# Vision transformer encoder with selective-scan fusion of text tokens

A Trainium2 kernel in raw Bass, and a series of changes to it. Each change is traced through the code, then its result is given.

The kernel embeds image patches, runs `DEPTH` transformer layers and then fuses text tokens through a scan, in successive blocks. Work is cut into units of two images, and in the layer block the tensor, scalar and vector engines all walk one sequence of steps given by `layers`, `begin` and `ticks`. Within a round the attention of one unit is mixed with the preparation of the next unit and the tail of the one before it. gpsimd splits queries and keys into three bf16 parts in `parts`, and sync copies them into `stack` in `NLD` pieces per unit. Inside the layer block, order between engines comes from semaphores; most target counts for a unit and step are worked out by `V` with a head start of `CREDIT` units, and those for the copies into `stack` by `VD` without one.

## The inputs

The reference program's inputs, by name, type and shape:

~~~text
x: float32 [64, 3, 224, 224]
txt: float32 [64, 32, 128]
L0_tok_conv_w: float32 [768, 128]
L0_tok_conv_b: float32 [128]
L0_tok_cls_token: float32 [1, 1, 128]
L0_tok_pos_embed: float32 [1, 197, 128]
L0_tok_ln1_w: float32 [4, 128]
L0_tok_ln1_b: float32 [4, 128]
L0_tok_qkv_w: float32 [4, 128, 384]
L0_tok_qkv_b: float32 [4, 384]
L0_tok_proj_w: float32 [4, 128, 128]
L0_tok_proj_b: float32 [4, 128]
L0_tok_ln2_w: float32 [4, 128]
L0_tok_ln2_b: float32 [4, 128]
L0_tok_fc1_w: float32 [4, 128, 256]
L0_tok_fc1_b: float32 [4, 256]
L0_tok_fc2_w: float32 [4, 256, 128]
L0_tok_fc2_b: float32 [4, 128]
L0_tok_norm_w: float32 [128]
L0_tok_norm_b: float32 [128]
L0_attn_ln_g: float32 [128]
L0_attn_ln_b: float32 [128]
L0_attn_W_proj: float32 [128, 256]
L0_attn_conv_w: float32 [128, 1, 4]
L0_attn_conv_b: float32 [128]
L0_attn_W_x: float32 [128, 64]
L0_attn_W_dt: float32 [32, 128]
L0_attn_b_dt: float32 [128]
L0_attn_A_log: float32 [128, 16]
L0_attn_D: float32 [128]
L0_ffn_W1: float32 [128, 128]
L0_ffn_b1: float32 [128]
L0_ffn_W2: float32 [128, 128]
L0_ffn_b2: float32 [128]
~~~

## The kernel

This version passes the check below. Parts that the changes do not touch are left out, as marked.

~~~python
from contextlib import ExitStack
import concourse.bass as bass
from concourse import mybir
F32 = mybir.dt.float32
BF16 = mybir.dt.bfloat16
ACT = mybir.ActivationFunctionType
ALU = mybir.AluOpType
AX = mybir.AxisListType
P = 128
ARENA = 33500
CREDIT = 3
def shift(u, d):
    q, par, lq = u
    n = par + d
    return (q + n // 2, n % 2, lq + n // 2)
def V(u, k=1, j=0):
    q, par = u[:2]
    return q * (2 * k) + ((par + CREDIT) * k + j + 1)
def VD(u, n):
    return u[0] * (16 * n) + 16 * n
def early_fusion(nc, x, txt, conv_w, conv_b, cls_token, pos_embed, ln1_w, ln1_b, qkv_w, qkv_b,
                 proj_w, proj_b, ln2_w, ln2_b, fc1_w, fc1_b, fc2_w, fc2_b, norm_w, norm_b,
                 m_ln_g, m_ln_b, m_W_proj, m_conv_w, m_conv_b, m_W_x, m_W_dt, m_b_dt, m_A_log, m_D,
                 f_W1, f_b1, f_W2, f_b2, out, scratch, debug=None):
    B, CH, IMG, _ = x.shape
    D = conv_w.shape[1]
    DEPTH = ln1_w.shape[0]
    NT = pos_embed.shape[1]
    PS = 16
    G = IMG // PS
    NP = G * G
    HEADS, HD = 8, D // 8
    HG = 4
    T2 = 2 * NT
    UNITS = B // 2
    PAIRS = UNITS // 2
    TXT = txt.shape[1]
    S = NT + TXT
    S2 = 2 * S
    NS = m_A_log.shape[1]
    RANK = m_W_dt.shape[0]
    TAPS = m_conv_w.shape[2]
    EPS = 1e-5
    KT = (P, NT - P)
    SCALE = HD ** -0.5
    with ExitStack() as ctx:
        def sb(name, shape, dt=F32):
            return ctx.enter_context(nc.sbuf_tensor(name, shape, dt))
        sems = {}
        def sem(name):
            if name not in sems:
                sems[name] = ctx.enter_context(nc.semaphore(name))
            return sems[name]
        def passed(eng):
            eng.sem_inc(sem("s_passed"), 1)
        ps = ctx.enter_context(nc.psum_tensor("ps", [P, 8, 512], F32))
# ... lines 57 to 84 left out
        def hu(u):
            _, par, lq = u
            return h[:, bass.ds(lq * (2 * T2) + par * T2, T2)]
        XW = G * IMG
# ... lines 89 to 102 left out
        NXL = 2 * 2 * CH
        with nc.Block() as block:
# ... lines 105 to 120 left out
            def _(sp):
# ... lines 122 to 130 left out
                def load(u):
                    q, par = u
                    for half in range(2):
                        for c in range(CH):
                            for b in range(2):
                                r = (half * CH + c) * PS
                                src = x[bass.ds(q * 4 + (par * 2 + b), 1), c].rearrange(
                                    "b (g i) w -> i (b g) w", i=PS)[:, :, 8 * half:]
                                dst = patches[r:r + PS, par, b].rearrange(
                                    "p (g w) -> p g w", w=IMG)[:, :, 0:IMG - 8 * half]
                                sp.dma_start(dst, src).then_inc(s_xl[par], 16)
                load((0, 0))
                load((0, 1))
                with sp.Fori(1, PAIRS) as q:
                    for par in range(2):
                        sp.wait_ge(s_emb, q * 2 + (par - 1))
                        passed(sp)
                        load((q, par))
            @block.tensor
# ... lines 150 to 164 left out
            def _(dve):
                dve.wait_ge(s_posT, 1)
                dve.tensor_scalar(posb[:, 1:NT], ps[:, 0, 1:NT], convb_col, None, ALU.add).then_inc(s_pose, 1)
                dve.tensor_scalar(h3[:, :, 0:1], cls_col.rearrange("p (a b) -> p a b", b=1).broadcast_to((P, B, 1)),
                                  ps[:, 0, 0:1], None, ALU.add).then_inc(s_hemb, 1)
                dve.wait_ge(s_pose, 1)
                with dve.Fori(0, PAIRS) as q:
                    for par in range(2):
                        dve.wait_ge(s_emb, q * 2 + (par + 1))
                        dst = h[:, bass.ds(q * (2 * T2) + par * T2, T2)].rearrange("p (b n) -> p b n", n=NT)
                        dve.tensor_tensor(dst[:, :, 1:NT],
                                          ps[:, 2 + par, 0:2 * NP].rearrange("p (b n) -> p b n", n=NP),
                                          posb[:, 1:NT].rearrange("p (a n) -> p a n", a=1).broadcast_to((P, 2, NP)),
                                          ALU.add).then_inc(s_hemb, 1)
        if debug == "embed":
            s_dbg = sem("s_dbg")
            with nc.Block() as block:
                @block.sync
                def _(sp):
                    sp.dma_start(out, h[:, :]).then_inc(s_dbg, 16)
                    sp.wait_ge(s_dbg, 16)
            return
        at[0] = 0
        stack = carve(2, 2, HEADS * T2, dt=BF16)
        vaug = carve(2, 2 * 2 * HEADS * 2 * HD)
        probs = carve(2, 2, HG, NT)
        onorm = carve(2, 2, T2)
# ... lines 192 to 198 left out
        qk32 = carve(2, T2)
        res32 = carve(2, T2)
        parts = carve(3, 2, T2, dt=BF16)
        act = carve(2, T2)
        wqkv_raw = carve(3 * D)
        wqk_perm = carve(2, D)
        bqkv_row = carve(3 * D)
        bqk_perm = carve(2, D)
        wq_f, wk_f, wv_f = carve(D), carve(D), carve(D)
        wproj_pad = carve(2, D)
        wproj_raw = carve(D)
        wfc1_raw = carve(2 * D)
        wfc1_f = carve(2 * D)
        wfc2 = carve(2, D)
        vecs = carve(8)
        bias = carve(8)
        msel = carve(HG, P, dt=BF16)
        L1W, L1B, L2W, L2B, PB, F2B, F1B = 0, 1, 2, 3, 4, 5, 6
        QB, KB, VB, HB, OB = 0, 1, 2, 3, 5
        Q_TERMS = (0, 0, 0, 1, 1, 2)
        K_TERMS = (0, 1, 2, 0, 1, 0)
        NLD = 2 * len(Q_TERMS)
        KROWS = HD * len(Q_TERMS)
        NWL = 4 + 1 + 1 + 1 + 1 + 1 + 1 + 6 + 2
        vau = [vaug[:, p_, :].rearrange("p (b t h c) -> p b t h c", b=2, t=2, h=HEADS) for p_ in range(2)]
        for n_ in ("p_centered p_squared p_vared p_logged p_rstd p_normed p_qk_mm p_v_mm p_qk_out p_v_out "
                   "p_hi p_res p_mid p_lo t_projected t_added t_centered t_squared t_vared t_logged t_rstd "
                   "t_normed t_fc1 t_gelu t_fc2 t_done").split():
            sem(n_)
        for n_ in "a_scores a_max a_hi a_res a_mid a_lo a_mT a_mrows a_keys a_exp a_pv a_sums a_logsum a_rsum a_out".split():
            sem(n_)
        STEPS = 4
        PER = {"a_scores": 8, "a_max": 8, "a_keys": 8, "a_exp": 8}
        W = {n_: PER.get(n_, STEPS) if n_[:2] == "a_" else 1 for n_ in sems if n_[:2] in ("p_", "t_", "a_")}
        def credit(eng, names):
            for n_ in names.split():
                eng.sem_inc(sems[n_], CREDIT * W[n_])
        def done(eng, name, u, j=0):
            eng.wait_ge(sems[name], V(u, W[name], j))
        s_stacked = [sem("s_stacked0"), sem("s_stacked1")]
        s_wld = sem("s_wld")
        s_fold = sem("s_fold")
        s_bmm = sem("s_bmm")
        s_bias = sem("s_bias")
        s_zero = sem("s_zero")
        s_ones = sem("s_ones")
        s_sel = sem("s_sel")
        FOLDS, BMMS, BIASES = 8, 2, 4
        def ticks(prep, tail):
            chain = (["p_center", "p_var", "p_qk", "p_v"] if prep else []) + (
                ["t_proj", "t_center", "t_var", "t_fc1", "t_fc2"] if tail else [])
            def link(i=STEPS):
                if chain and (prep or i > 0):
                    yield chain.pop(0), 0, 0, 0
            for i in range(STEPS):
                ahead = (0, i + 1) if i + 1 < STEPS else (1, 0) if prep else None
                behind = (0, i - 1) if i > 0 else (-1, STEPS - 1) if tail else None
                if ahead:
                    yield "scores", *ahead, 0
                yield "keys", 0, i, 0
                yield from link(i)
                if ahead:
                    yield "scores", *ahead, 1
                    yield "max", *ahead, 0
                yield "keys", 0, i, 1
                yield from link(i)
                if behind:
                    yield "values", *behind, 0
                if ahead:
                    yield "mrow", *ahead, 0
                if i % 2 == 1:
                    yield from link()
            yield from ((c, 0, 0, 0) for c in chain)
        def begin():
            yield "scores", 0, 0, 0
            yield "scores", 0, 0, 1
            yield "max", 0, 0, 0
            yield "mrow", 0, 0, 0
        def layers(eng, fold, rnd, chain_only, run=lambda u, steps: None, at_block=lambda: None):
            with eng.Fori(0, DEPTH) as L:
                base = L * PAIRS
                fold(L)
                first, last = (base, 0, 0), (base + (PAIRS - 1), 1, PAIRS - 1)
                chain_only(first, "prep")
                run(first, begin())
                rnd(first, prep=True, tail=False)
                with eng.Fori(0, PAIRS - 1) as it:
                    at_block()
                    rnd((base + it, 1, it), prep=True, tail=True)
                    rnd((base + it + 1, 0, it + 1), prep=True, tail=True)
                at_block()
                rnd(last, prep=False, tail=True)
                run(last, (("values", 0, STEPS - 1, 0),))
                chain_only(last, "tail")
        PREP = ("p_center", "p_var", "p_qk", "p_v")
        TAIL = ("t_proj", "t_center", "t_var", "t_fc1", "t_fc2")
        with nc.Block() as block:
            @block.sync
            def _(sp):
                def fold(L):
                    sp.wait_ge(s_zero, 5)
                    done(sp, "t_done", (L * PAIRS - 1, 1, 0))
                    pw = proj_w[bass.ds(L, 1)].rearrange("a (g i d) n -> (a i) d g n", g=2, i=HG)
                    for i in range(HG):
                        sp.dma_start(wproj_pad[32 * i:32 * i + HD], pw[i]).then_inc(s_wld, 16)
                    sp.dma_start(wqkv_raw, qkv_w[bass.ds(L, 1)].rearrange("a k n -> (a k) n")).then_inc(s_wld, 16)
                    sp.dma_start(bqkv_row[0:1], qkv_b[bass.ds(L, 1)]).then_inc(s_wld, 16)
                    sp.dma_start(wproj_raw, proj_w[bass.ds(L, 1)].rearrange("a k n -> (a k) n")).then_inc(s_wld, 16)
                    sp.dma_start(wfc1_raw, fc1_w[bass.ds(L, 1)].rearrange("a k n -> (a k) n")).then_inc(s_wld, 16)
                    f2 = fc2_w[bass.ds(L, 1)].rearrange("a (c k) n -> (a c) k n", c=2)
                    for c in range(2):
                        sp.dma_start(wfc2[:, c, :], f2[c]).then_inc(s_wld, 16)
                    for col, v in ((L1W, ln1_w), (L1B, ln1_b), (L2W, ln2_w), (L2B, ln2_b), (PB, proj_b), (F2B, fc2_b)):
                        sp.dma_start(vecs[:, col:col + 1], v[bass.ds(L, 1)].rearrange("a d -> d a")).then_inc(s_wld, 16)
                    f1b = fc1_b[bass.ds(L, 1)].rearrange("a (c d) -> c d a", c=2)
                    for c in range(2):
                        sp.dma_start(vecs[:, F1B + c:F1B + c + 1], f1b[c]).then_inc(s_wld, 16)
                def move(u):
                    par = u[1]
                    done(sp, "p_lo", u)
                    done(sp, "a_keys", shift(u, -2), 7)
                    passed(sp)
                    for side, terms in ((0, Q_TERMS), (1, K_TERMS)):
                        for t, part in enumerate(terms):
                            dst = stack[t * HD:(t + 1) * HD, par, side, :].rearrange("d (h n) -> d h n", h=HEADS)
                            sp.dma_start(dst, parts[:, part, side, :]).then_inc(s_stacked[par], 16)
                def chain_only(u, what):
                    if what == "prep":
                        move(u)
                def rnd(u, prep, tail):
                    if prep:
                        move(shift(u, 1))
                layers(sp, fold, rnd, chain_only)
                sp.wait_ge(s_stacked[0], VD((DEPTH * PAIRS - 1, 0, 0), NLD))
                sp.wait_ge(s_stacked[1], VD((DEPTH * PAIRS - 1, 1, 0), NLD))
            @block.gpsimd
            def _(pool):
                credit(pool, "p_hi p_res p_mid p_lo")
                pool.memset(vaug, 1.0).then_inc(s_ones, 1)
                pool.memset(msel, 0.0).then_inc(s_sel, 1)
                pool.wait_ge(s_sel, 1)
                for part in range(3):
                    pool.affine_select(out=msel, in_=msel, compare_op=ALU.not_equal, fill=1.0,
                                       base=-HG * part, pattern=[[-1, HG], [0, P]],
                                       channel_multiplier=1).then_inc(s_sel, 1)
                    pool.wait_ge(s_sel, part + 2)
                def split(u):
                    par = u[1]
                    done(pool, "p_qk_out", u)
                    pu = shift(u, -1)
                    pool.wait_ge(s_stacked[pu[1]], VD(pu, NLD))
                    passed(pool)
                    pool.tensor_scalar(parts[:, 0], qk32, 1.0, 0.0, ALU.mult, ALU.add).then_inc(sems["p_hi"], 1)
                    done(pool, "p_hi", u)
                    pool.tensor_tensor(res32, qk32, parts[:, 0], ALU.subtract).then_inc(sems["p_res"], 1)
                    done(pool, "p_res", u)
                    passed(pool)
                    pool.tensor_scalar(parts[:, 1], res32, 1.0, 0.0, ALU.mult, ALU.add).then_inc(sems["p_mid"], 1)
                    done(pool, "p_mid", u)
                    pool.tensor_tensor(parts[:, 2], res32, parts[:, 1], ALU.subtract).then_inc(sems["p_lo"], 1)
                def chain_only(u, what):
                    if what == "prep":
                        split(u)
                def rnd(u, prep, tail):
                    if prep:
                        split(shift(u, 1))
                layers(pool, lambda L: None, rnd, chain_only)
            @block.tensor
            def _(pe):
                credit(pe, "p_centered p_vared p_qk_mm p_v_mm t_projected t_centered t_vared t_fc1 t_fc2 "
                           "a_scores a_mT a_keys a_pv")
                pe.wait_ge(s_sel, 4)
                pe.wait_ge(s_ones, 1)
                pe.wait_ge(s_zero, 5)
                def fold(L):
                    pe.wait_ge(s_fold, L * FOLDS + FOLDS)
                    for col, w, b, ln in ((QB, wqk_perm[:, 0], bqk_perm[:, 0], L1B), (KB, wqk_perm[:, 1], bqk_perm[:, 1], L1B),
                                          (VB, wqkv_raw[:, 2 * D:3 * D], bqkv_row[:, 2 * D:3 * D], L1B),
                                          (HB, wfc1_raw[:, 0:D], None, L2B), (HB + 1, wfc1_raw[:, D:2 * D], None, L2B)):
                        last = pe.matmul(ps[:, 5, col:col + 1], w, vecs[:, ln:ln + 1], start=True, stop=b is None)
                        if b is not None:
                            last = pe.matmul(ps[:, 5, col:col + 1], b, e0[:, :], start=False, stop=True)
                    last.then_inc(s_bmm, 1)
                    pe.wait_ge(s_bias, L * BIASES + 3)
                    pe.matmul(ps[:, 6, 0:1], wproj_raw, bias[:, VB:VB + 1], start=True, stop=True).then_inc(s_bmm, 1)
                def chain(name, u, after):
                    par = u[1]
                    if name == "p_center":
                        done(pe, "t_done", shift(u, -3))
                        done(pe, "p_qk_out", shift(u, -1))
                        done(pe, "p_v_out", shift(u, -1))
                        if after is not None:
                            done(pe, "t_done", after)
                        pe.matmul(ps[:, 5, 0:T2], center[:, :], hu(u), start=True, stop=True).then_inc(sems["p_centered"], 1)
# ... lines 393 to 406 left out
                    elif name == "t_proj":
                        done(pe, "p_v_out", after)
                        done(pe, "p_qk_out", after)
                        done(pe, "t_done", shift(u, -1))
                        done(pe, "a_out", u, STEPS - 1)
                        for g in range(2):
                            last = pe.matmul(ps[:, 5, 0:T2], wproj_pad[:, g, :], onorm[:, par, g, :], start=(g == 0), stop=(g == 1))
# ... lines 414 to 430 left out
                def attend(name, u, i, t):
# ... lines 432 to 436 left out
                    if name == "scores":
                        if i == 0 and t == 0:
                            pe.wait_ge(s_stacked[par], VD(u, NLD))
                        done(pe, "a_max", u, 2 * i + t - 1)
                        for hh in range(HG):
# ... lines 442 to 452 left out
                    elif name == "keys":
# ... lines 454 to 456 left out
                        for hh in range(HG):
# ... lines 458 to 460 left out
                            last = pe.matmul(o, msel[:, hh, 0:KT[t]], mrows[:, ap, 0:NT], start=False, stop=True)
                        last.then_inc(sems["a_keys"], 1)
                    elif name == "values":
                        done(pe, "a_exp", u, 2 * i + 1)
# ... lines 465 to 470 left out
                def chain_only(u, what):
                    for name in (PREP if what == "prep" else TAIL):
                        chain(name, u, shift(u, -1) if what == "prep" else u)
                def run(u, steps):
                    for name, d, i, t in steps:
                        attend(name, shift(u, d), i, t)
                def rnd(u, prep, tail):
                    for name, d, i, t in ticks(prep, tail):
                        if name in PREP:
                            chain(name, shift(u, 1), None)
                        elif name in TAIL:
                            chain(name, shift(u, -1), shift(u, 1) if prep else u)
                        else:
                            attend(name, shift(u, d), i, t)
                layers(pe, fold, rnd, chain_only, run)
            @block.scalar
            def _(sc):
                credit(sc, "p_squared p_logged p_rstd p_qk_out t_squared t_logged t_rstd t_gelu "
                           "a_exp a_logsum a_rsum")
                def fold(L):
                    exp_ln_tables()
                    sc.wait_ge(s_bias, L * BIASES + BIASES)
                def exp_ln_tables():
                    sc.preload_act_table_set("natural_log_exp_and_others")
                def rstd(pre, u):
                    done(sc, pre + "_vared", u)
                    sc.activation(rs, ps[:, 6, 0:T2], ACT.Ln, bias=eps_col[:, :]).then_inc(sems[pre + "_logged"], 1)
                    done(sc, pre + "_logged", u)
                    sc.activation(rs, rs, ACT.Exp, scale=-0.5).then_inc(sems[pre + "_rstd"], 1)
# ... lines 500 to 516 left out
                def attend(name, u, i, t):
                    ap = i % 2
                    if name == "keys":
                        done(sc, "a_keys", u, 2 * i + t)
                        done(sc, "a_pv", u, i - 2)
                        sc.activation(probs[0:KT[t], ap, t].rearrange("p (a b) n -> p a (b n)", a=2),
                                      ps[0:KT[t], 2:4, 0:2 * NT], ACT.Exp).then_inc(sems["a_exp"], 1)
                    elif name == "values":
                        done(sc, "a_sums", u, i)
                        done(sc, "a_out", u, i - 2)
# ... lines 527 to 529 left out
                def chain_only(u, what):
                    for name in (PREP if what == "prep" else TAIL):
                        chain(name, u)
                def run(u, steps):
                    for name, d, i, t in steps:
                        attend(name, shift(u, d), i, t)
                def rnd(u, prep, tail):
                    for name, d, i, t in ticks(prep, tail):
                        if name in PREP:
                            chain(name, shift(u, 1))
                        elif name in TAIL:
                            chain(name, shift(u, -1))
                        else:
                            attend(name, shift(u, d), i, t)
                layers(sc, fold, rnd, chain_only, run, exp_ln_tables)
            @block.vector
            def _(dve):
# ... lines 547 to 551 left out
                def fold(L):
                    dve.wait_ge(s_wld, L * (16 * NWL) + 16 * NWL)
                    for s_ in range(2):
                        dve.tensor_copy(wqk_perm[:, s_].rearrange("p (d h) -> p d h", h=HEADS),
                                        wqkv_raw[:, s_ * D:(s_ + 1) * D].rearrange("p (h d) -> p d h", h=HEADS)).then_inc(s_fold, 1)
                        dve.tensor_copy(bqk_perm[:, s_].rearrange("p (d h) -> p d h", h=HEADS),
                                        bqkv_row[:, s_ * D:(s_ + 1) * D].rearrange("p (h d) -> p d h", h=HEADS)).then_inc(s_fold, 1)
                    dve.wait_ge(s_fold, L * FOLDS + 4)
                    for dst, src, ln in ((wq_f, wqk_perm[:, 0], L1W), (wk_f, wqk_perm[:, 1], L1W),
                                         (wv_f, wqkv_raw[:, 2 * D:3 * D], L1W), (wfc1_f, wfc1_raw, L2W)):
                        dve.tensor_scalar(dst, src, vecs[:, ln:ln + 1], None, ALU.mult).then_inc(s_fold, 1)
                    dve.wait_ge(s_bmm, L * BMMS + 1)
                    dve.tensor_scalar(bias[:, QB:QB + 1], ps[:, 5, QB:QB + 1], SCALE, None, ALU.mult).then_inc(s_bias, 1)
                    dve.tensor_copy(bias[:, KB:VB + 1], ps[:, 5, KB:VB + 1]).then_inc(s_bias, 1)
                    dve.tensor_tensor(bias[:, HB:HB + 2], ps[:, 5, HB:HB + 2], vecs[:, F1B:F1B + 2], ALU.add).then_inc(s_bias, 1)
# ... lines 567 to 569 left out
                def chain(name, u):
                    par = u[1]
                    if name == "p_var" or name == "t_var":
                        pre = name[0]
                        done(dve, pre + "_rstd", u)
                        dve.tensor_tensor(y, ps[:, 5, 0:T2], rs, ALU.mult).then_inc(sems[pre + "_normed"], 1)
                    elif name == "p_v":
                        done(dve, "p_v_mm", u)
                        done(dve, "a_pv", shift(u, -2), STEPS - 1)
                        for t in range(2):
                            src = ps[0:KT[t], 5, :].rearrange("p (b t h c) -> p b t h c", b=2, t=2, h=HEADS)[:, :, t]
                            for b in range(2):
                                last = dve.tensor_copy(vau[par][0:KT[t], b, t, :, 0:HD], src[:, b])
                        last.then_inc(sems["p_v_out"], 1)
                    elif name == "t_proj":
                        done(dve, "t_projected", u)
                        dve.scalar_tensor_tensor(hu(u), ps[:, 5, 0:T2], bias[:, OB:OB + 1], hu(u), ALU.add, ALU.add).then_inc(sems["t_added"], 1)
                    elif name == "t_fc2":
                        done(dve, "t_fc2", u)
                        dve.scalar_tensor_tensor(hu(u), ps[:, 5, 0:T2], vecs[:, F2B:F2B + 1], hu(u), ALU.add, ALU.add).then_inc(sems["t_done"], 1)
                def attend(name, u, i, t):
                    par = u[1]
                    b, g = divmod(i, 2)
                    ap = i % 2
                    mp = mparts[:, ap]
                    if name == "scores":
                        done(dve, "a_scores", u, 2 * i + t)
                        dve.tensor_reduce(negmax[0:KT[t], ap, t], ps[0:KT[t], 0:2, 0:2 * NT].rearrange(
                            "p a (b n) -> p a b n", b=2), AX.X, ALU.max, negate=True).then_inc(sems["a_max"], 1)
                    elif name == "max":
                        done(dve, "a_max", u, 2 * i + 1)
                        done(dve, "a_mT", u, i - 2)
                        dve.tensor_copy(mp[:, :, 0:HG], negmax[:, ap]).then_inc(sems["a_hi"], 1)
                        done(dve, "a_hi", u, i)
                        dve.tensor_tensor(negres[:, ap], negmax[:, ap], mp[:, :, 0:HG], ALU.subtract).then_inc(sems["a_res"], 1)
                        done(dve, "a_res", u, i)
                        dve.tensor_copy(mp[:, :, HG:2 * HG], negres[:, ap]).then_inc(sems["a_mid"], 1)
                        done(dve, "a_mid", u, i)
                        dve.tensor_tensor(mp[:, :, 2 * HG:3 * HG], negres[:, ap], mp[:, :, HG:2 * HG], ALU.subtract).then_inc(sems["a_lo"], 1)
                    elif name == "mrow":
                        done(dve, "a_mT", u, i)
                        done(dve, "a_keys", u, 2 * (i - 2) + 1)
                        dve.tensor_copy(mrows[0:32, ap, 0:NT], ps[0:32, 7, 0:NT]).then_inc(sems["a_mrows"], 1)
                    elif name == "values":
                        done(dve, "a_pv", u, i)
                        done(dve, "a_logsum", u, i - 2)
                        passed(dve)
                        dve.stream_shuffle(sums[:, ap], ps[:, 4, 0:NT], [HD + k % HD for k in range(32)]).then_inc(sems["a_sums"], 1)
                        done(dve, "a_rsum", u, i)
                        done(dve, "t_projected", shift(u, -2))
                        dve.tensor_tensor(onorm[:, par, g, b * NT:(b + 1) * NT], ps[:, 4, 0:NT], rsum[:, ap], ALU.mult).then_inc(sems["a_out"], 1)
                def chain_only(u, what):
                    for name in (PREP if what == "prep" else TAIL):
                        chain(name, u)
                def run(u, steps):
                    for name, d, i, t in steps:
                        attend(name, shift(u, d), i, t)
                def rnd(u, prep, tail):
                    for name, d, i, t in ticks(prep, tail):
                        if name in PREP:
                            chain(name, shift(u, 1))
                        elif name in TAIL:
                            chain(name, shift(u, -1))
                        else:
                            attend(name, shift(u, d), i, t)
                layers(dve, fold, rnd, chain_only, run)
        if debug == "layers":
            s_dbg = sem("s_dbg")
            with nc.Block() as block:
                @block.sync
                def _(sp):
                    sp.dma_start(out, h[:, :]).then_inc(s_dbg, 16)
                    sp.wait_ge(s_dbg, 16)
            return
        at[0] = 0
        txt_rows = carve(2, D)
        hc, skip, yn, zz = carve(S2), carve(S2), carve(S2), carve(S2)
        sq3, rs3 = carve(S2), carve(S2)
        PADW = TAPS - 1
        xpad = carve(2, S + 2 * PADW)
        cv = carve(2, S2)
        ex, op, lg = carve(2 * S2), carve(2 * S2), carve(2 * S2)
        lz = carve(S2)
        dbc = carve(2, S2)
        bres = carve(2, S2)
        uu = carve(2, 2, S2)
        delta = carve(2, 2, S2)
        du = carve(2, 2, S2)
# ... lines 658 to 679 left out
        for n_ in ("n_centered n_squared n_vared n_logged n_rstd n_scaled n_normed n_txt n_txt_out "
# ... lines 681 to 685 left out
                   "f_gated f_added f_centered f_squared f_vared f_logged f_rstd f_normed f_mm1 f_gelu f_mm2 f_out f_T f_rows").split():
            sem(n_)
            W[n_] = 2 * TAPS if n_ == "conv_step" else 1
        for n_ in "m_b m_brep m_inp m_c m_decay m_scan m_prod m_sum".split():
            sem(n_)
            W[n_] = NS
        s_txt = [sem("s_txt0"), sem("s_txt1")]
        s_stored = [sem("s_stored0"), sem("s_stored1")]
        s_w3, s_set, s_set2, s_mm3, s_ev3, s_neg = (sem(n_) for n_ in "s_w3 s_set s_set2 s_mm3 s_ev3 s_neg".split())
        PRE = ("n_center", "n_var", "txt", "k_center", "k_var", "g_center", "g_var", "xz", "conv", "z1", "su1", "z2",
               "su2", "z3", "su3", "dbc", "split", "dt", "sd1", "sd2", "sd3", "du")
        POST = ("gate", "f_center", "f_var", "f_1", "f_2", "f_T")
        def ticks3(pre, post):
            chain = (list(POST) if post else []) + (list(PRE) if pre else [])
            yield "start", 0
            for n in range(NS):
                yield "ahead", n + 1
                yield "step", n
                for c in chain[:2]:
                    yield c, 0
                chain = chain[2:]
            assert not chain
        def fusion(eng, rnd, chain_only, at_block=lambda: None):
            first, last = (0, 0, 0), (PAIRS - 1, 1, PAIRS - 1)
            chain_only(first, "pre")
# ... lines 711 to 718 left out
        def images(ap, n=S):
            return ap.rearrange("p (b n) -> p b n", n=n)
        def flat(ap):
            return ap.rearrange("p a n -> p (a n)")
        with nc.Block() as block:
            @block.sync
            def _(sp):
                sp.wait_ge(s_set, 7)
                def put(dst, src):
                    sp.dma_start(dst, src).then_inc(s_w3, 16)
                put(wp_raw, m_W_proj)
                put(wx_pad[:, 0:RANK + 2 * NS], m_W_x)
# ... lines 731 to 740 left out
                def load_txt(u):
                    q, par = u[:2]
                    done(sp, "n_txt", shift(u, -2))
                    src = txt[bass.ds(q * 4 + 2 * par, 2)].rearrange("b n d -> (b n) d")
                    sp.dma_start(txt_rows[0:2 * TXT, par, :], src).then_inc(s_txt[par], 16)
                def store(u):
                    q, par = u[:2]
                    done(sp, "f_rows", u)
                    o = out[bass.ds(q * 4 + 2 * par, 2)].rearrange("b n d -> n b d")
                    r = rows.rearrange("p (b t) d -> p b t d", b=2)
                    sp.dma_start(o[0:P], r[:, :, 0]).then_inc(s_stored[par], 16)
                    sp.dma_start(o[P:S], r[0:S - P, :, 1]).then_inc(s_stored[par], 16)
                def chain_only(u, what):
                    if what == "pre":
                        load_txt(u)
                    else:
                        store(u)
                def rnd(u, pre, post):
                    if pre:
                        load_txt(shift(u, 1))
                    if post:
                        store(shift(u, -1))
# ... lines 763 to 810 left out
                def inputs(u, n):
                    par = u[1]
                    if n == 0:
                        done(pool, "du_out", u)
                    done(pool, "m_brep", u, n)
                    done(pool, "m_scan", u, n - 2)
                    pool.tensor_tensor(flat(inp[:, n % 2]), flat(du[:, par]), flat(brep[:, n % 2]), ALU.mult).then_inc(sems["m_inp"], 1)
                def chain_only(u, what):
                    for name in (PRE if what == "pre" else POST):
                        chain(name, u)
                def rnd(u, pre, post):
                    for name, n in ticks3(pre, post):
                        if name == "start":
                            inputs(u, 0)
                        elif name == "ahead" and n < NS:
                            inputs(u, n)
                        elif name in PRE:
                            chain(name, shift(u, 1))
                fusion(pool, rnd, chain_only)
            @block.tensor
            def _(pe):
# ... lines 832 to 841 left out
                def center_of(src, pre):
                    pe.matmul(ps[:, 6, 0:src.shape[-1]], center[:, :], src, start=True, stop=True).then_inc(sems[pre + "_centered"], 1)
                def var_of(n, pre, u):
                    done(pe, pre + "_squared", u)
                    pe.matmul(ps[:, 7, 0:n], mean[:, :], sq3[:, 0:n], start=True, stop=True).then_inc(sems[pre + "_vared"], 1)
                def chain(name, u, after=None):
                    par = u[1]
                    if name == "n_center":
# ... lines 850 to 906 left out
                def rep_b(u, n):
                    if n == 0:
                        done(pe, "b_lo", u)
                    done(pe, "m_brep", u, n - 1)
                    for k in range(2):
                        last = pe.matmul(ps[:, k, 0:S2], bsel[:, n, :], bcs[:, u[1], k, :], start=True, stop=True)
                    last.then_inc(sems["m_b"], 1)
                def rep_c(u, n):
                    done(pe, "m_prod", u, n - 1)
                    for k in range(2):
                        last = pe.matmul(ps[:, 2 + k, 0:S2], bsel[:, NS + n, :], bcs[:, u[1], k, :], start=True, stop=True)
                    last.then_inc(sems["m_c"], 1)
                def add_up(u, n):
                    par = u[1]
                    if n == 0:
                        done(pe, "f_gated", shift(u, -2))
                        pe.matmul(ps[:, 4 + par, 0:S2], diagD, uu[:, par, 0, :], start=True, stop=False)
                        pe.matmul(ps[:, 4 + par, 0:S2], diagD, uu[:, par, 1, ::-1], start=False, stop=False)
                    done(pe, "m_prod", u, n)
                    pe.matmul(ps[:, 4 + par, 0:S2], ident[:, :], prod[:, n % 2, 0, :], start=False, stop=False)
                    pe.matmul(ps[:, 4 + par, 0:S2], ident[:, :], prod[:, n % 2, 1, ::-1], start=False,
                              stop=(n == NS - 1)).then_inc(sems["m_sum"], 1)
                def chain_only(u, what):
                    for name in (PRE if what == "pre" else POST):
                        chain(name, u, u)
                def rnd(u, pre, post):
                    for name, n in ticks3(pre, post):
                        if name == "start":
                            rep_b(u, 0)
                            rep_c(u, 0)
                        elif name == "ahead":
                            if n < NS:
                                rep_b(u, n)
                        elif name == "step":
                            if n + 1 < NS:
                                rep_c(u, n + 1)
                            add_up(u, n)
                        elif name in PRE:
                            chain(name, shift(u, 1))
                        else:
                            chain(name, shift(u, -1), u)
                fusion(pe, rnd, chain_only)
            @block.scalar
            def _(sc):
# ... lines 951 to 953 left out
                def exp_ln_tables():
                    sc.preload_act_table_set("natural_log_exp_and_others")
# ... lines 956 to 965 left out
                def squared(n, pre, u):
                    done(sc, pre + "_centered", u)
                    sc.activation(sq3[:, 0:n], ps[:, 6, 0:n], ACT.Square).then_inc(sems[pre + "_squared"], 1)
                def rstd(n, pre, u):
                    done(sc, pre + "_vared", u)
                    sc.activation(rs3[:, 0:n], ps[:, 7, 0:n], ACT.Ln, bias=eps_col[:, :]).then_inc(sems[pre + "_logged"], 1)
                    done(sc, pre + "_logged", u)
                    sc.activation(rs3[:, 0:n], rs3[:, 0:n], ACT.Exp, scale=-0.5).then_inc(sems[pre + "_rstd"], 1)
                def exp_neg_abs(dst, src, pre, u):
                    sc.activation(dst, src, ACT.Abs).then_inc(sems[pre + "_abs"], 1)
                    done(sc, pre + "_abs", u)
                    sc.activation(dst, dst, ACT.Exp, scale=-1.0).then_inc(sems[pre + "_exp"], 1)
                def chain(name, u):
                    par = u[1]
# ... lines 980 to 1027 left out
                def rep_b(u, n):
                    done(sc, "m_b", u, n)
                    done(sc, "m_inp", u, n - 2)
                    sc.activation(brep[:, n % 2], ps[:, 0:2, 0:S2], ACT.Copy).then_inc(sems["m_brep"], 1)
                def decays(u, n):
                    par = u[1]
                    if n == 0:
                        done(sc, "sd_out", u)
                    done(sc, "m_scan", u, n - 2)
                    o = decay[:, n % 2].rearrange("p k (b s) -> p (k b) s", b=2)[:, :, 1:S]
                    i = delta[:, par].rearrange("p k (b s) -> p (k b) s", b=2)[:, :, 1:S]
                    sc.activation(o, i, ACT.Exp, scale=amat[:, n:n + 1]).then_inc(sems["m_decay"], 1)
                def chain_only(u, what):
                    for name in (PRE if what == "pre" else POST):
                        chain(name, u)
                def rnd(u, pre, post):
                    for name, n in ticks3(pre, post):
                        if name == "start" or (name == "ahead" and n < NS):
                            rep_b(u, n)
                            decays(u, n)
                        elif name in PRE:
                            chain(name, shift(u, 1))
                        elif name in POST:
                            chain(name, shift(u, -1))
                fusion(sc, rnd, chain_only, exp_ln_tables)
            @block.vector
            def _(dve):
                credit(dve, "n_scaled n_normed n_txt_out k_normed k_res g_normed conv_step su_err su_out sd_err sd_out "
                            "z_arg z_out f_gated f_added f_normed f_out m_scan m_prod")
                dve.wait_ge(s_w3, 16 * 18)
                dve.tensor_scalar(wp_f, wp_raw, mvec[:, LG:LG + 1], None, ALU.mult).then_inc(s_ev3, 1)
                dve.wait_ge(s_set, 7)
                dve.tensor_scalar(diagD, ident[:, :], mvec[:, DV:DV + 1], None, ALU.mult).then_inc(s_ev3, 1)
                dve.wait_ge(s_mm3, 1)
                dve.tensor_copy(bxz, ps[:, 6, 0:2]).then_inc(s_ev3, 1)
# ... lines 1063 to 1076 left out
                def chain(name, u):
                    par = u[1]
                    if name == "n_var":
# ... lines 1080 to 1084 left out
                        done(dve, "n_scaled", u)
                        dve.tensor_scalar(o, o, mvec[:, NB:NB + 1], None, ALU.add).then_inc(sems["n_normed"], 1)
                    elif name == "txt":
                        done(dve, "n_txt", u)
# ... lines 1089 to 1111 left out
                    elif name in ("su3", "sd3"):
# ... lines 1113 to 1117 left out
                        else:
                            done(dve, "m_decay", shift(u, -2), NS - 1)
                            dst = delta[:, par]
                        dve.scalar_tensor_tensor(flat(dst), flat(cv), 0.0, lg, ALU.max, ALU.add).then_inc(sems[pre + "_out"], 1)
                    elif name == "gate":
                        done(dve, "m_sum", u, NS - 1)
# ... lines 1124 to 1129 left out
                def step(u, n):
                    done(dve, "m_inp", u, n)
                    done(dve, "m_decay", u, n)
                    dve.tensor_tensor_scan(flat(state[:, n % 2]), flat(decay[:, n % 2]), flat(inp[:, n % 2]), 0.0,
                                           ALU.mult, ALU.add).then_inc(sems["m_scan"], 1)
                    done(dve, "m_scan", u, n)
                    done(dve, "m_c", u, n)
                    done(dve, "m_sum", u, n - 2)
                    dve.tensor_tensor(prod[:, n % 2], state[:, n % 2], ps[:, 2:4, 0:S2], ALU.mult).then_inc(sems["m_prod"], 1)
                def chain_only(u, what):
                    for name in (PRE if what == "pre" else POST):
                        chain(name, u)
                def rnd(u, pre, post):
                    for name, n in ticks3(pre, post):
                        if name == "step":
                            step(u, n)
                        elif name in PRE:
                            chain(name, shift(u, 1))
                        elif name in POST:
                            chain(name, shift(u, -1))
                fusion(dve, rnd, chain_only)
_INS = ["x", "txt", "L0_tok_conv_w", "L0_tok_conv_b", "L0_tok_cls_token", "L0_tok_pos_embed", "L0_tok_ln1_w",
# ... lines 1152 to 1156 left out
def kernel(**inputs):
# ... lines 1158 to 1162 left out
    for name in _INS:
        a = _np.ascontiguousarray(inputs[name])
        arrays[f"in_{name}"] = a
        args.append(nc.dram_tensor(f"in_{name}", a.shape, mybir.dt.from_np(a.dtype), kind="ExternalInput").ap())
    b, tokens, dim = inputs["x"].shape[0], inputs["L0_tok_pos_embed"].shape[1], inputs["L0_tok_conv_w"].shape[1]
    out = nc.dram_tensor("out_0", (b, tokens + inputs["txt"].shape[1], dim), F32, kind="ExternalOutput").ap()
    scratch = nc.dram_tensor("scratch", (2, 3, 2, dim, 2 * tokens), BF16, kind="Internal").ap()
# ... lines 1170 to 1173 left out
~~~

## The check

Each version is built for the chip and then run in the instruction-level simulator with its race detector on. The run must end, and the outputs must be finite and agree with the reference within bounds. A version can fail by a data race (a PSUM bank conflict among them), a semaphore race, a deadlock, NaN or inf, wrong values, a read of memory that it has not written, or a refusal by the build. The simulator fills memory that was never written with NaN and refuses most reads of bytes that still belong to an earlier tile.

## Change 1, to the kernel above

~~~diff
--- before.py
+++ after.py
@@ -315,13 +315,16 @@
                         sp.dma_start(vecs[:, F1B + c:F1B + c + 1], f1b[c]).then_inc(s_wld, 16)
                 def move(u):
                     par = u[1]
-                    done(sp, "p_lo", u)
-                    done(sp, "a_keys", shift(u, -2), 7)
-                    passed(sp)
-                    for side, terms in ((0, Q_TERMS), (1, K_TERMS)):
-                        for t, part in enumerate(terms):
-                            dst = stack[t * HD:(t + 1) * HD, par, side, :].rearrange("d (h n) -> d h n", h=HEADS)
-                            sp.dma_start(dst, parts[:, part, side, :]).then_inc(s_stacked[par], 16)
+                    for part, name in enumerate(("p_hi", "p_mid", "p_lo")):
+                        done(sp, name, u)
+                        if part == 0:
+                            done(sp, "a_keys", shift(u, -2), 7)
+                        passed(sp)
+                        for side, terms in ((0, Q_TERMS), (1, K_TERMS)):
+                            for t in range(len(terms)):
+                                if terms[t] == part:
+                                    dst = stack[t * HD:(t + 1) * HD, par, side, :].rearrange("d (h n) -> d h n", h=HEADS)
+                                    sp.dma_start(dst, parts[:, part, side, :]).then_inc(s_stacked[par], 16)
                 def chain_only(u, what):
                     if what == "prep":
                         move(u)
~~~

The change makes `move` wait for `p_hi`, `p_mid` and `p_lo` in turn and start, after each wait, the copies into `stack` that read that part. Two things are to be checked: whether each wait covers every byte of `parts` that its copies read, and whether `s_stacked[par]` still gets `NLD` increments of 16 per unit, all behind the `a_keys` wait that frees `stack`.

`split` on gpsimd writes `parts[:, 0]` with the instruction that increments `p_hi`, `parts[:, 1]` with the one for `p_mid` and `parts[:, 2]` with the one for `p_lo`. Under `if terms[t] == part` a copy reads `parts[:, part, side, :]`, and it is issued behind `done(sp, name, u)` for that same part. Each wait therefore covers all the bytes its copies read. For the next unit gpsimd first waits for `VD(pu, NLD)`, so no part is rewritten under a running copy.

`Q_TERMS` and `K_TERMS` each hold 0 three times, 1 twice and 2 once. The three passes issue 6, 4 and 2 copies, 12 in all, which is `NLD`; 12 * 16 = 192 is the step of `VD`. The destination rows still follow `t`.

The `a_keys` wait stands in pass 0, ahead of all 12 copies. For unit m = 2 * q + par it asks 8 * m + 16, the count after step 7 of unit m - 2 with the credit of 24. gpsimd reaches `p_lo` without needing this unit's copies, so the earlier waits close no circle.

Verdict: it passes the check.

Result: the version passed the check.

## Change 2, on top of change 1

This one passes the check and is taken as given; a later change starts from it.

~~~diff
--- before.py
+++ after.py
@@ -253,21 +253,24 @@
             for i in range(STEPS):
                 ahead = (0, i + 1) if i + 1 < STEPS else (1, 0) if prep else None
                 behind = (0, i - 1) if i > 0 else (-1, STEPS - 1) if tail else None
+                normed = (0, i - 2) if i > 1 else (-1, STEPS - 2 + i) if tail else None
                 if ahead:
                     yield "scores", *ahead, 0
                 yield "keys", 0, i, 0
+                if normed:
+                    yield "norm", *normed, 0
                 yield from link(i)
                 if ahead:
                     yield "scores", *ahead, 1
                     yield "max", *ahead, 0
                 yield "keys", 0, i, 1
                 yield from link(i)
+                if i % 2 == 1:
+                    yield from link()
+                if ahead:
+                    yield "mrow", *ahead, 0
                 if behind:
                     yield "values", *behind, 0
-                if ahead:
-                    yield "mrow", *ahead, 0
-                if i % 2 == 1:
-                    yield from link()
             yield from ((c, 0, 0, 0) for c in chain)
         def begin():
             yield "scores", 0, 0, 0
@@ -288,7 +291,7 @@
                     rnd((base + it + 1, 0, it + 1), prep=True, tail=True)
                 at_block()
                 rnd(last, prep=False, tail=True)
-                run(last, (("values", 0, STEPS - 1, 0),))
+                run(last, (("norm", 0, STEPS - 2, 0), ("values", 0, STEPS - 1, 0), ("norm", 0, STEPS - 1, 0)))
                 chain_only(last, "tail")
         PREP = ("p_center", "p_var", "p_qk", "p_v")
         TAIL = ("t_proj", "t_center", "t_var", "t_fc1", "t_fc2")
@@ -618,6 +621,7 @@
                         done(dve, "a_logsum", u, i - 2)
                         passed(dve)
                         dve.stream_shuffle(sums[:, ap], ps[:, 4, 0:NT], [HD + k % HD for k in range(32)]).then_inc(sems["a_sums"], 1)
+                    elif name == "norm":
                         done(dve, "a_rsum", u, i)
                         done(dve, "t_projected", shift(u, -2))
                         dve.tensor_tensor(onorm[:, par, g, b * NT:(b + 1) * NT], ps[:, 4, 0:NT], rsum[:, ap], ALU.mult).then_inc(sems["a_out"], 1)
~~~

## Change 3, on top of change 2

~~~diff
--- before.py
+++ after.py
@@ -257,8 +257,6 @@
                 if ahead:
                     yield "scores", *ahead, 0
                 yield "keys", 0, i, 0
-                if normed:
-                    yield "norm", *normed, 0
                 yield from link(i)
                 if ahead:
                     yield "scores", *ahead, 1
@@ -621,7 +619,6 @@
                         done(dve, "a_logsum", u, i - 2)
                         passed(dve)
                         dve.stream_shuffle(sums[:, ap], ps[:, 4, 0:NT], [HD + k % HD for k in range(32)]).then_inc(sems["a_sums"], 1)
-                    elif name == "norm":
                         done(dve, "a_rsum", u, i)
                         done(dve, "t_projected", shift(u, -2))
                         dve.tensor_tensor(onorm[:, par, g, b * NT:(b + 1) * NT], ps[:, 4, 0:NT], rsum[:, ap], ALU.mult).then_inc(sems["a_out"], 1)
~~~

The change removes `norm` from `ticks` and returns the `onorm` write to `values`, keeping the later place of `values` and the `norm` entries in the closing `run`. Two things are to be checked: whether each unit's last `values` precedes its `t_proj` on every engine, and whether the remaining `norm` entries issue nothing on the tensor, scalar and vector engines.

The last `values` of a unit is `behind` = (-1, 3) in tick 0 of the next round. With `prep`, the four preparation names take the two links of tick 0 and the first two of tick 1, so `t_proj` falls to the third link of tick 1. Without `prep`, `link(0)` yields nothing and `t_proj` is the first link of tick 1. For `last`, `chain_only(last, "tail")` follows the closing `run`. The three engines walk this same order, so `values` comes first on each.

The `onorm` write now waits straight behind its shuffle. `a_rsum` needs that shuffle's `a_sums` and the `a_out` of step i - 2, two `values` steps back. `t_projected` of `shift(u, -2)` belongs to tick 1 of the round before the unit's own, or to the previous layer's tail. Both are issued earlier.

The vector engine's `attend` tests only "scores", "max", "mrow" and "values", and no printed test on the tensor or scalar engine names `norm`. The two entries add nothing. The single `values` there supplies step 3, so `a_out` gets four increments per unit.

Verdict: it passes the check.

Result: the version passed the check.

## Change 4, to the kernel above

~~~diff
--- before.py
+++ after.py
@@ -247,8 +247,8 @@
         def ticks(prep, tail):
             chain = (["p_center", "p_var", "p_qk", "p_v"] if prep else []) + (
                 ["t_proj", "t_center", "t_var", "t_fc1", "t_fc2"] if tail else [])
-            def link(i=STEPS):
-                if chain and (prep or i > 0):
+            def link():
+                if chain:
                     yield chain.pop(0), 0, 0, 0
             for i in range(STEPS):
                 ahead = (0, i + 1) if i + 1 < STEPS else (1, 0) if prep else None
@@ -256,12 +256,12 @@
                 if ahead:
                     yield "scores", *ahead, 0
                 yield "keys", 0, i, 0
-                yield from link(i)
+                yield from link()
                 if ahead:
                     yield "scores", *ahead, 1
                     yield "max", *ahead, 0
                 yield "keys", 0, i, 1
-                yield from link(i)
+                yield from link()
                 if behind:
                     yield "values", *behind, 0
                 if ahead:
~~~

The change drops the condition `prep or i > 0` from `link`, so a round without `prep` also takes chain links in tick 0. Two things are to be checked: whether `t_proj`'s wait on `a_out` in `rnd(last, prep=False, tail=True)` needs only `values` steps issued before it, and whether rounds with `prep` yield the same sequence as before.

In `rnd(last, prep=False, tail=True)` the chain holds only the five tail names. Tick 0 now yields "scores", `keys` 0, and then `link()` hands out `t_proj` of the unit before `last`; call its number n. That unit's `values` step 3 is `behind` = (-1, 3), yielded later in the same tick. The tensor engine's `done(pe, "a_out", u, STEPS - 1)` asks 4 * n + 16, and the previous round issued only steps 0 to 2, which bring `a_out` to 4 * n + 15.

The missing increment is the vector engine's `onorm` write for step 3. The vector engine walks the same order and meets its own `t_proj` first, where `done(dve, "t_projected", u)` asks n + 4. Only the tensor engine's `t_proj` matmul raises that count from n + 3, and it stands behind the `a_out` wait. The `values` matmul that feeds `a_pv` is behind it too. Each engine waits for the other.

In rounds with `prep` the old condition `prep or i > 0` was true in every tick. Those rounds yield the same sequence as before, so the circle first closes in the last round of a layer.

Verdict: it deadlocks.

Result: the version deadlocked.

~~~text
DeadlockException: Deadlock detected!
simulate(): machine quiescent with 14 timeline(s) still parked — deadlock:
  Core 0: PE waits for DVE, DVE waits for PE.
  The program has branches, so an instruction said to be still to come may never run.
  Core 0: PE is stuck at I-1527 (Matmult, kernel.py:413): a_out (Sem150) is 135 and must be >= 136. DVE I-2368 (TensorTensor, kernel.py:620) adds 1 on each pass of its loop, and DVE is stuck in that loop at I-2774; 15 more instructions would add to it.
  Core 0: DVE is stuck at I-2774 (TensorScalarPtr, kernel.py:586): t_projected (Sem124) is 33 and must be >= 34. PE I-1111 (Matmult, kernel.py:413) adds 1 on each pass of its loop, and PE is stuck in that loop at I-1527; 3 more instructions would add to it.
[cut]
~~~
